# A change to a kernel

A Trainium2 kernel in Tile for eight cores. Each change is traced through the code before it is run; then its result is given, and at the end why.

## The inputs

From the reference program:

~~~python
kernel_name = 'mk_adaln_d1_jaxref_r4_23281b'
_drawn_inputs = setup_float32
def setup_float32(seed: int=0):
    np.random.seed(seed)
    _w = jnp.asarray
    def _L0_attn_setup():
        import jax, jax.numpy as jnp
        import numpy as np
        B, T, C = (64, 64, 256)
        N_HEAD, HEAD_SIZE, KV_RANK = (16, 64, 128)
        BLOCK_SIZE = 64
        key = jax.random.key(0)
        ks = jax.random.split(key, 5)
        HD = N_HEAD * HEAD_SIZE
        def init(k, shape):
            fan_in = shape[0]
            bound = 1.0 / np.sqrt(fan_in)
            return jax.random.uniform(k, shape, jnp.float32, -bound, bound)
        return {'x': jax.random.normal(ks[0], (B, T, C), jnp.float32), 'w_kv_down': init(ks[1], (C, KV_RANK)), 'w_kv_up': init(ks[2], (KV_RANK, 2 * HD)), 'w_q': init(ks[3], (C, HD)), 'w_out': init(ks[4], (HD, C))}
    _L0_attn_in = _L0_attn_setup()
    def _L0_ffn_setup():
        import jax, jax.numpy as jnp
        import numpy as np
        E, K, D, F = (8, 2, 256, 1024)
        EPS = 1e-06
        B, S = (2, 256)
        key = jax.random.key(0)
        ks = jax.random.split(key, 6)
        s_in = 1.0 / np.sqrt(D)
        s_mid = 1.0 / np.sqrt(F)
        return {'x': jax.random.normal(ks[0], (B, S, D), dtype=jnp.float32), 'Wg': jax.random.normal(ks[1], (D, E), dtype=jnp.float32) * s_in, 'gamma': jnp.ones((E, D), dtype=jnp.float32), 'beta': jnp.zeros((E, D), dtype=jnp.float32), 'W1': jax.random.normal(ks[2], (E, D, F), dtype=jnp.float32) * s_in, 'b1': jnp.zeros((E, F), dtype=jnp.float32), 'W2': jax.random.normal(ks[3], (E, F, D), dtype=jnp.float32) * s_mid, 'b2': jnp.zeros((E, D), dtype=jnp.float32)}
    _L0_ffn_in = _L0_ffn_setup()
    _L0_c = _w((lambda *s: np.random.randn(*s).astype(np.float32) * 0.05)(4, 256))
    _L0_wmod = _w((lambda *s: np.random.randn(*s).astype(np.float32) * 0.05)(256, 6 * 256) * 256 ** (-0.5))
    _d = {'L0_attn_x': _L0_attn_in['x'], 'L0_attn_w_kv_down': _L0_attn_in['w_kv_down'], 'L0_attn_w_kv_up': _L0_attn_in['w_kv_up'], 'L0_attn_w_q': _L0_attn_in['w_q'], 'L0_attn_w_out': _L0_attn_in['w_out'], 'L0_ffn_Wg': _L0_ffn_in['Wg'], 'L0_ffn_gamma': _L0_ffn_in['gamma'], 'L0_ffn_beta': _L0_ffn_in['beta'], 'L0_ffn_W1': _L0_ffn_in['W1'], 'L0_ffn_b1': _L0_ffn_in['b1'], 'L0_ffn_W2': _L0_ffn_in['W2'], 'L0_ffn_b2': _L0_ffn_in['b2'], 'L0_c': _L0_c, 'L0_wmod': _L0_wmod}
    _x0 = _d['L0_attn_x']
    _d['L0_attn_x'] = jax.random.normal(jax.random.fold_in(jax.random.key(0), 1), (4, 1024, 256), dtype=_x0.dtype)
    del _x0
    return _d
def setup_float32(seed=0):
    import zlib
    import numpy as np
    out = dict(_drawn_inputs(seed))
    spreads = {'L0_ffn_gamma': (1.0, 0.6),
     'L0_ffn_beta': (0.0, 2.0),
     'L0_ffn_b1': (0.0, 2.0),
     'L0_ffn_b2': (0.0, 2.0)}
    factors = {'L0_attn_w_kv_down': 8.0,
     'L0_attn_w_kv_up': 8.0,
     'L0_attn_w_q': 8.0,
     'L0_attn_w_out': 8.0,
     'L0_ffn_Wg': 6.883,
     'L0_ffn_W1': 8.0,
     'L0_ffn_W2': 6.395}
    for name, (base, spread) in spreads.items():
        noise = np.random.default_rng([zlib.crc32(name.encode()), seed]).standard_normal(out[name].shape)
        drawn = base * np.exp(spread * noise) if base else spread * noise
        out[name] = jnp.asarray(drawn.astype(out[name].dtype))
    for name, factor in factors.items():
        out[name] = (out[name] * factor).astype(out[name].dtype)
    return out
def setup_inputs():
    return {k: jnp.asarray(v).astype(jnp.bfloat16) for k, v in setup_float32(0).items()}
~~~

## The kernel

This version passes the check below. Parts that the changes do not touch are left out, as marked.

~~~python
from contextlib import ExitStack
import numpy as np
import concourse.bass as bass
import concourse.tile as tile
from concourse import mybir
F32 = mybir.dt.float32
F16 = mybir.dt.float16
BF = mybir.dt.bfloat16
U32 = mybir.dt.uint32
AF = mybir.ActivationFunctionType
ALU = mybir.AluOpType
AXX = mybir.AxisListType.X
P = 128
C = 112
def input_shard_spec():
    return {
        "L0_attn_x": (("core_a", "core_b"), None, None),
        "L0_c": (("core_a", "core_b"), None),
    }
def kernel(tc, ins, outs):
    nc = tc.nc
    x = ins["L0_attn_x"]
    out = outs[0]
    pid = nc.sync.partition_id()
    par = pid % 2
    ident_d = nc.inline_tensor(np.eye(P, dtype=np.float32), name="ident_d")
    tri_d = nc.inline_tensor(np.triu(np.ones((P, P), np.float16), 1), name="tri_d")
    pat = np.zeros((64, 2 * P), np.float16)
    for a in range(64):
        pat[a, 0:P] = 1.0 if a == 0 else np.where(np.arange(P) // 2 == a, 32768.0, 0.0)
        pat[a, P:2 * P] = 0.0 if a == 0 else np.where(np.arange(P) % 64 < a, -32768.0, 0.0)
    pat_d = nc.inline_tensor(pat, name="pat_d")
    flag_np = np.ones((8, P), np.float32)
    flag_np[0::2, 0] = 0.0
    flag_d = nc.inline_tensor(flag_np, name="flag_d")
    es = ExitStack()
    with es:
        sb = es.enter_context(tc.sbuf_pool(name="const", bufs=1))
        ps = es.enter_context(tc.psum_pool(name="ps", bufs=1))
        def psS(name):
            return ps.tile([P, 512], F32, name=name, tag="S", bufs=3)
        def psT(name):
            return ps.tile([P, 512], F32, name=name, tag="T", bufs=2)
        def psY(name, dt=F32):
            return ps.tile([P, 512] if dt == F32 else [P, 1024], dt, name=name, tag="Y", bufs=2)
        def psM(name, dt=F32):
            return ps.tile([P, 512] if dt == F32 else [P, 1024], dt, name=name, tag="M", bufs=1)
        es1 = ExitStack()
        at = es1.enter_context(tc.sbuf_pool(name="attn", bufs=1))
        es2 = ExitStack()
        fr = es2.enter_context(tc.sbuf_pool(name="front", bufs=1, side="right"))
        xs_t = [fr.tile([P, 2, 256], BF, name=f"xs{i}") for i in range(4)]
        wmod = fr.tile([P, 2, 1536], BF, name="wmod")
        wq = fr.tile([P, 2, 1024], BF, name="wq")
        wup = fr.tile([P, 2048], BF, name="wup")
        wdn = fr.tile([P, 2, 128], BF, name="wdn")
        vec = sb.tile([P, P], BF, name="vec")
        idf = sb.tile([P, P], F32, name="idf")
        flag = sb.tile([P, 1], F32, name="flag")
        patt = sb.tile([P, 2 * P], F16, name="patt")
        wo = at.tile([P, 8, 256], BF, name="wo")
        wg = sb.tile([P, 2, 8], BF, name="wg")
        b2 = sb.tile([8, 256], BF, name="b2")
        xo = sb.tile([P, 4, 256], BF, name="xo")
        tri = sb.tile([P, P], F16, name="tri")
        nc.scalar.dma_start(out=vec[0:2, :], in_=ins["L0_c"].rearrange("o (k p) -> (o k) p", p=P))
        nc.scalar.dma_start(out=vec[2:18, :], in_=ins["L0_ffn_gamma"].rearrange("e (k p) -> (e k) p", p=P))
        nc.scalar.dma_start(out=vec[18:34, :], in_=ins["L0_ffn_beta"].rearrange("e (k p) -> (e k) p", p=P))
        nc.scalar.dma_start(out=vec[34:98, :], in_=ins["L0_ffn_b1"].rearrange("e (k p) -> (e k) p", p=P))
        nc.sync.dma_start(out=xs_t[0][0:1, 0, :], in_=x[0, 0:1, :])
        nc.sync.dma_start(out=xs_t[0][1:128, 0, :], in_=x[0, bass.ds(par, 127), :])
        nc.sync.dma_start(out=xs_t[0][:, 1, :], in_=x[0, bass.ds(par + 127, 128), :])
        nc.gpsimd.dma_start(out=idf[:], in_=ident_d[:, :])
        nc.scalar.dma_start(out=wmod[:, :, 0:512], in_=ins["L0_wmod"][:, 0:512].rearrange("(k p) f -> p k f", p=P))
        nc.sync.dma_start(out=patt[64:128, :], in_=pat_d[:, :])
        nc.scalar.dma_start(out=wdn[:], in_=ins["L0_attn_w_kv_down"].rearrange("(k p) f -> p k f", p=P))
        nc.sync.dma_start(out=wq[:], in_=ins["L0_attn_w_q"].rearrange("(k p) f -> p k f", p=P))
        nc.scalar.dma_start(out=wup[:], in_=ins["L0_attn_w_kv_up"][:, :])
        nc.sync.dma_start(out=flag[:], in_=flag_d[bass.ds(pid, 1), :].rearrange("o p -> p o"))
        def late_loads():
            nc.sync.dma_start(out=xs_t[1][:], in_=x[0, bass.ds(par + 255, 256), :].rearrange("(k p) c -> p k c", p=P))
            nc.sync.dma_start(out=wmod[:, :, 512:1536], in_=ins["L0_wmod"][:, 512:1536].rearrange("(k p) f -> p k f", p=P))
            nc.sync.dma_start(out=wo[:], in_=ins["L0_attn_w_out"].rearrange("(k p) f -> p k f", p=P))
            for i in range(2, 4):
                nc.sync.dma_start(out=xs_t[i][:], in_=x[0, bass.ds(par + (256 * i - 1), 256), :].rearrange("(k p) c -> p k c", p=P))
            nc.sync.dma_start(
                out=xo[:],
                in_=x[0].rearrange("(i r two) c -> r i two c", two=2, r=P)[:, :, bass.ds(par, 1), :].rearrange("r i o c -> r i (o c)"),
            )
            nc.sync.dma_start(out=tri[:], in_=tri_d[:, :])
            nc.sync.dma_start(out=wg[:], in_=ins["L0_ffn_Wg"].rearrange("(k p) f -> p k f", p=P))
            nc.sync.dma_start(out=b2[:], in_=ins["L0_ffn_b2"][:, :])
        wsrc = fr.tile([P, 512], F16, name="wsrc")
        nc.vector.memset(wsrc[:], 0.0)
        idh = sb.tile([P, P], F16, name="idh")
        idb = sb.tile([P, P], BF, name="idb")
        ones = sb.tile([P, P], F16, name="ones")
        nc.vector.memset(ones[:], 1.0)
        nc.vector.tensor_copy(idb[:], idf[:])
        nc.vector.tensor_copy(idh[:], idf[:])
        mhalf = sb.tile([P, 4], F32, name="mhalf")
        nc.gpsimd.memset(mhalf[:], -0.5)
        neg = sb.tile([P, 512], BF, name="neg")
# ... lines 104 to 106 left out
        iot = sb.tile([P, 8], F32, name="iot")
        nc.gpsimd.iota(iot[:], pattern=[[1, 8]], base=0, channel_multiplier=0, allow_small_or_imprecise_dtypes=True)
        iotC = sb.tile([P, C], F16, name="iotC")
        nc.gpsimd.iota(iotC[:], pattern=[[1, C]], base=-1024, channel_multiplier=0, allow_small_or_imprecise_dtypes=True)
        Pt = at.tile([P, 4, 1024], BF, name="Pt")
        nc.gpsimd.memset(Pt[:, :, 0:64], 0.0)
        def rstd(dst, var, eps):
            nc.gpsimd.tensor_scalar(out=dst, in0=var, scalar1=eps, scalar2=None, op0=ALU.add)
            nc.gpsimd.tensor_tensor(out=dst, in0=dst, in1=mhalf[:, 0:dst.shape[-1]], op=ALU.pow)
        def warm(n, name="warm"):
            w = psT(name)
            for _ in range(n):
                nc.tensor.matmul(w[:], wsrc[:, 0:128], wsrc[:], start=True, stop=True)
        warm(20)
        pv = psM("pv", BF)
        nc.tensor.transpose(pv[:, 0:98], vec[0:98, :], idb[0:98, 0:98])
        vT = sb.tile([P, 98], F32, name="vT")
        nc.vector.tensor_copy(vT[:], pv[:, 0:98])
        sc = sb.tile([P, 2], F32, name="sc")
        nc.scalar.activation(sc[:], vT[:, 0:2], AF.Exp, scale=-1.0)
        nc.vector.tensor_scalar(out=sc[:], in0=sc[:], scalar1=1.0, scalar2=None, op0=ALU.add)
        nc.vector.reciprocal(sc[:], sc[:])
        scb = sb.tile([P, 2], F16, name="scb")
        nc.vector.tensor_tensor(out=scb[:], in0=sc[:], in1=vT[:, 0:2], op=ALU.mult)
        pm = psM("pm")
        for j in range(4):
            for k in range(2):
                nc.tensor.matmul(pm[:, j:j + 1], wmod[:, k, 128 * j:128 * j + 128], scb[:, k:k + 1], start=(k == 0), stop=(k == 1))
        modc = sb.tile([P, 4], F32, name="modc")
        nc.vector.tensor_copy(modc[:, 0:2], pm[:, 0:2])
        nc.vector.tensor_scalar(out=modc[:, 2:4], in0=pm[:, 2:4], scalar1=1.0, scalar2=None, op0=ALU.add)
        modr = sb.tile([P, 4, 256], F32, name="modr")
        ga, sbm, cbm, gb = (modr[:, j, :] for j in range(4))
        wog = at.tile([P, 8, 256], F16, name="wog")
        b2g = sb.tile([8, 256], F16, name="b2g")
        scr = sb.tile([P, 2, P], F16, name="scr")
        def mod_row(j):
            def f():
                s0 = (512, 768, 1024, 1280)[j]
                if j == 0:
                    for k in range(2):
                        nc.gpsimd.tensor_copy(scr[:, k, :], scb[:, k:k + 1].to_broadcast([P, P]))
                pr = psM("pr")
                for k in range(2):
                    nc.tensor.matmul(pr[:, 0:256], scr[:, k, :], wmod[:, k, s0:s0 + 256], start=(k == 0), stop=(k == 1))
                if j in (0, 3):
                    sg = at.tile([P, 256], F32, name="sg")
                    nc.vector.tensor_scalar(out=sg[:], in0=pr[:, 0:256], scalar1=0.0, scalar2=2.0, op0=ALU.is_ge, op1=ALU.mult)
                    nc.scalar.activation(modr[:, j, :], pr[:, 0:256], AF.Abs)
                    nc.gpsimd.tensor_scalar(out=modr[:, j, :], in0=modr[:, j, :], scalar1=0.25, scalar2=None, op0=ALU.max)
                    nc.vector.scalar_tensor_tensor(out=modr[:, j, :], in0=sg[:], scalar=-1.0, in1=modr[:, j, :], op0=ALU.add, op1=ALU.mult)
                elif j == 2:
                    nc.vector.tensor_scalar(out=modr[:, j, :], in0=pr[:, 0:256], scalar1=1.0, scalar2=None, op0=ALU.add)
                else:
                    nc.scalar.copy(modr[:, j, :], pr[:, 0:256])
                if j == 0:
                    for k in range(8):
                        nc.gpsimd.tensor_tensor(out=wog[:, k, :], in0=wo[:, k, :], in1=ga, op=ALU.mult)
                if j == 3:
                    nc.gpsimd.tensor_tensor(out=b2g[:], in0=b2[:], in1=modr[0:8, 3, :], op=ALU.mult)
            return f
        KP = at.tile([P, 8, 1024], F16, name="KP")
        ka = at.tile([P, 16, 1024], F16, name="ka")
        V = at.tile([P, 8, 16, 65], F16, name="V")
        nc.gpsimd.memset(V[:, 1:8, :, 64:65], 1.0)
        qab = [at.tile([P, 8, P], F16, name=f"qa{n}") for n in range(4)]
        for n in range(4):
            nc.vector.tensor_copy(qab[n][64:128, :, :], patt[64:128, P:2 * P].unsqueeze(1).to_broadcast([64, 8, P]))
        mnb = [at.tile([P, 32], F16, name=f"mn{n}") for n in range(2)]
        for n in range(2):
            nc.vector.memset(mnb[n][:], 0.0)
        QPs, qas, ysbs = {}, {}, {}
        def front(i):
            xs = xs_t[i]
            xn = fr.tile([P, 2, 256], F16, name="xn", bufs=2)
            hT = fr.tile([P, 2, 256], F16, name="hT", bufs=2)
            lat = fr.tile([P, 256], F16, name="lat", bufs=2)
            QP = at.tile([P, 8, P], F16, name="QP", bufs=2)
# ... lines 185 to 187 left out
            def f0():
                st = fr.tile([P, 2, 6], F32, name="st", bufs=2)
                mv = fr.tile([P, 2, 2], F32, name="mv", bufs=2)
                rs = fr.tile([P, 2], F32, name="rs", bufs=2)
# ... lines 192 to 195 left out
                for k in range(2):
                    nc.vector.tensor_scalar(out=xn[:, k, :], in0=xs[:, k, :], scalar1=mv[:, k, 0:1], scalar2=rs[:, k:k + 1],
                                            op0=ALU.subtract, op1=ALU.mult)
                for k in range(2):
                    o = 256 * i + 128 * k
                    (nc.vector if i == 0 else nc.gpsimd).tensor_copy(
                        ka[64:128, :, o:o + 128], patt[64:128, 0:P].unsqueeze(1).to_broadcast([64, 16, P]))
            def f1():
                pt = ps.tile([P, 1024], F16, name="pt", tag="S", bufs=3)
                for c in range(2):
                    for k in range(2):
                        nc.tensor.transpose(pt[:, 256 * c + 128 * k:256 * c + 128 * k + 128], xn[:, k, 128 * c:128 * c + 128], idh[:])
                nc.vector.tensor_scalar(out=hT[:, 0, :], in0=pt[:, 0:256], scalar1=modc[:, 2:3], scalar2=modc[:, 0:1], op0=ALU.mult, op1=ALU.add)
                nc.scalar.activation(hT[:, 1, :], pt[:, 256:512], AF.Identity, bias=modc[:, 1:2], scale=modc[:, 3:4])
            def f2():
                pl = psS("pl")
# ... lines 212 to 214 left out
            def fq(g):
                def f():
                    hTo = [hT[:, c, :].rearrange("p (n two) -> p n two", two=2)[:, :, 1] for c in range(2)]
                    pq = psS("pq")
                    for hq in range(4):
                        hp = 4 * g + hq
                        for c in range(2):
                            nc.tensor.matmul(pq[:, 128 * hq:128 * hq + 128], wq[:, c, 128 * hp:128 * hp + 128], hTo[c], start=(c == 0), stop=(c == 1))
                    nc.scalar.mul(QP[:, 4 * g:4 * g + 4, :].rearrange("p h q -> p (h q)"), pq[:], 0.125)
                return f
            def qdma(hf):
                def f():
                    for s in range(2):
                        nc.sync.dma_start(out=qas[i, hf][0:64, s::2, :], in_=QP[64 * s:64 * s + 64, 4 * hf:4 * hf + 4, :])
                return f
            def fk(g):
                def f():
                    pk = psS("pk")
                    for hq in range(2):
                        hp = 2 * g + hq
                        nc.tensor.matmul(pk[:, 256 * hq:256 * hq + 256], wup[:, 128 * hp:128 * hp + 128], lat[:], start=True, stop=True)
                    nc.scalar.copy(KP[:, 2 * g:2 * g + 2, 256 * i:256 * i + 256], pk[:].rearrange("p (h t) -> p h t", h=2))
                    if g % 2 == 1:
                        for s in range(2):
                            nc.sync.dma_start(out=ka[0:64, 4 * (g - 1) + s:4 * g + 4:2, 256 * i:256 * i + 256],
                                              in_=KP[64 * s:64 * s + 64, 2 * g - 2:2 * g + 2, 256 * i:256 * i + 256])
                return f
            def fv(k, n):
                def f():
                    kb = 2 * i + k
                    pvv = psS("pvv")
                    nc.tensor.matmul(pvv[:], lat[:, 128 * k:128 * k + 128], wup[:, 1024 + 512 * n:1536 + 512 * n], start=True, stop=True)
                    src = pvv[:].rearrange("p (h d) -> p h d", d=64)
                    if kb == 0:
                        nc.scalar.activation(V[:, kb, 8 * n:8 * n + 8, 0:64], src, AF.Copy, scale=flag[:, 0:1])
                        if n == 0:
                            nc.vector.tensor_scalar(out=V[:, 0, :, 64], in0=ones[:, 0:16], scalar1=flag[:, 0:1], scalar2=None, op0=ALU.mult)
                    else:
                        nc.scalar.copy(V[:, kb, 8 * n:8 * n + 8, 0:64], src)
                return f
            return [f0, f1, f2, fk(0), fk(1), fq(0), fk(2), fk(3), fq(1)], [qdma(0), qdma(1)] + [fv(k, n) for n in range(2) for k in range(2)]
        def maxp(i, hf):
            n = 256 * (i + 1)
            st = {}
            def pair(j):
                def f():
                    QP = QPs[i]
                    if j == 0:
                        st["mg"] = at.tile([P, 8], F32, name="mg", bufs=3)
                        st["ma"] = at.tile([P, 8], F32, name="ma", bufs=3)
                    mg, ma = st["mg"], st["ma"]
                    hp = 4 * hf + j
                    banks = [(0, n)] if n <= 512 else [(0, n - 512), (n - 512, 512)]
                    for bi, (n0, w) in enumerate(banks):
                        sm = [psS("sm0"), psS("sm1")]
                        for s in range(2):
                            nc.tensor.matmul(sm[s][:, 0:w], QP[64 * s:64 * s + 64, hp, :],
                                             KP[64 * s:64 * s + 64, hp, n0:n0 + w], start=True, stop=True)
                        for s in range(2):
                            h = 2 * j + s
                            if bi + 1 < len(banks):
                                nc.vector.tensor_reduce(out=ma[:, h:h + 1], in_=sm[s][:, 0:w], axis=AXX, op=ALU.max)
                            else:
                                jk = at.tile([P, 512], BF, name="jk", bufs=1)
                                nc.vector.tensor_tensor_reduce(out=jk[:, 0:w], in0=sm[s][:, 0:w], in1=neg[:, 512 - w:512], scale=1.0,
                                                               scalar=(-3e38 if len(banks) == 1 else ma[:, h:h + 1]),
                                                               op0=ALU.add, op1=ALU.max, accum_out=mg[:, h:h + 1])
                return f
            def fin():
                mn = mnb[(2 * i + hf) % 2]
                nc.vector.tensor_scalar(out=mn[:, 0:8], in0=st["mg"][:], scalar1=-1.0, scalar2=None, op0=ALU.mult)
                mt = at.tile([P, 32], F16, name="mt", bufs=2)
                nc.vector.transpose(mt[:], mn[:])
                for a in range(4):
                    nc.sync.dma_start(out=qas[i, hf][64:65, :, 32 * a:32 * a + 32], in_=mt[32 * a:32 * a + 8, :])
            return [pair(j) for j in range(4)] + [fin]
        slot = [0]
        pend = []
        def attn_steps(i, hf):
            if hf == 0:
                ysbs[i] = at.tile([P, 1024], F16, name="ysb", bufs=2)
# ... lines 296 to 298 left out
            def step(hx):
                def f():
# ... lines 301 to 328 left out
                    def pvmm():
                        for u in range(per):
# ... lines 331 to 341 left out
                            if hl == g0 + gn - 1:
                                yv = yp[:, 0:65 * gn].rearrange("p (h d) -> p h d", d=65)
                                rl = at.tile([P, 3], F32, name="rl", bufs=3)
# ... lines 345 to 353 left out
        def flush():
            while pend:
                pend.pop(0)()
        rr = sb.tile([P, 4, 256], F32, name="rr")
        xh = sb.tile([P, 4, 256], F16, name="xh")
        csum = sb.tile([P, 8], F32, name="csum")
        cwh = sb.tile([P, 4, 8], F16, name="cwh")
        selh = sb.tile([P, 4, 8], F16, name="selh")
        posm = sb.tile([P, 4, 8], F32, name="posm")
        cwT = sb.tile([8, 4, P], F16, name="cwT")
        mine = sb.tile([P, 4, 256], BF, name="mine")
        def wg_colsum():
            pg = psM("pgs")
            for c in range(2):
                nc.tensor.matmul(pg[:, 0:8], ones[:], wg[:, c, :], start=(c == 0), stop=(c == 1))
            nc.vector.tensor_copy(csum[:], pg[:, 0:8])
        def post(i):
            st_ = {}
            def p0():
                yT = sb.tile([P, 8, P], F16, name="yT", bufs=1)
                st_["yT"] = yT
                pyt = psM("pyt", F16)
                for c in range(8):
                    nc.tensor.transpose(pyt[:, 128 * c:128 * c + 128], ysbs[i][:, 128 * c:128 * c + 128], idh[:])
                nc.vector.tensor_copy(yT[:].rearrange("p c q -> p (c q)"), pyt[:])
            def p1():
                po = psM("po")
                yT = st_["yT"]
                for c in range(8):
                    nc.tensor.matmul(po[:, 0:256], yT[:, c, :], wog[:, c, :], start=(c == 0), stop=(c == 7))
                x2 = sb.tile([P, 256], F32, name="x2", bufs=2)
                xf = sb.tile([P, 256], F32, name="xf", bufs=2)
                nc.vector.tensor_tensor(out=x2[:], in0=po[:, 0:256], in1=xo[:, i, :], op=ALU.add)
                st = sb.tile([P, 6], F32, name="st2", bufs=2)
                mv = sb.tile([P, 2], F32, name="mv2", bufs=2)
                mv3 = sb.tile([P, 2], F32, name="mv3", bufs=2)
                rs = sb.tile([P, 1], F32, name="rs2", bufs=2)
                rs3 = sb.tile([P, 1], F32, name="rs3", bufs=2)
                sd3 = sb.tile([P, 1], F32, name="sd3", bufs=2)
# ... lines 393 to 397 left out
                st3 = sb.tile([P, 6], F32, name="st3", bufs=2)
# ... lines 399 to 402 left out
                nc.vector.reciprocal(sd3[:], rs3[:])
                nc.gpsimd.tensor_tensor(out=rr[:, i, :], in0=xf[:], in1=gb, op=ALU.mult)
                nc.gpsimd.tensor_tensor(out=rr[:, i, :], in0=rr[:, i, :], in1=x2[:], op=ALU.add)
                st_["mv3"], st_["sd3"] = mv3, sd3
            def p2():
                mv3, sd3 = st_["mv3"], st_["sd3"]
                pxt = psM("pxt", F16)
                for c in range(2):
                    nc.tensor.transpose(pxt[:, 128 * c:128 * c + 128], xh[:, i, 128 * c:128 * c + 128], idh[:])
                xhT = sb.tile([P, 256], F16, name="xhT", bufs=2)
                nc.scalar.copy(xhT[:], pxt[:, 0:256])
                st_["xhT"] = xhT
            def p3():
                mv3, sd3, xhT = st_["mv3"], st_["sd3"], st_["xhT"]
                pg = psM("pg")
                for c in range(2):
                    nc.tensor.matmul(pg[:, 0:8], xhT[:, 128 * c:128 * c + 128], wg[:, c, :], start=(c == 0), stop=(c == 1))
                tmp8 = sb.tile([P, 8], F32, name="tmp8", bufs=2)
                scr8 = sb.tile([P, 8], F32, name="scr8", bufs=2)
                top = sb.tile([P, 8], F32, name="top", bufs=2)
                tix = sb.tile([P, 8], U32, name="tix", bufs=2)
                tixf = sb.tile([P, 2], F32, name="tixf", bufs=2)
                dw = sb.tile([P, 1], F32, name="dw", bufs=2)
                w12 = sb.tile([P, 2], F32, name="w12", bufs=2)
                oh = sb.tile([P, 2, 8], F32, name="oh", bufs=2)
# ... lines 428 to 435 left out
                nc.vector.tensor_tensor(out=selh[:, i, :], in0=oh[:, 0, :], in1=oh[:, 1, :], op=ALU.add)
                nc.vector.tensor_scalar(out=w12[:, 0:1], in0=dw[:], scalar1=1.0, scalar2=None, op0=ALU.add)
                nc.vector.reciprocal(w12[:, 0:1], w12[:, 0:1])
                nc.vector.tensor_tensor(out=w12[:, 1:2], in0=w12[:, 0:1], in1=dw[:], op=ALU.mult)
                nc.vector.tensor_scalar(out=oh[:, 0, :], in0=oh[:, 0, :], scalar1=w12[:, 0:1], scalar2=None, op0=ALU.mult)
                nc.vector.scalar_tensor_tensor(out=cwh[:, i, :], in0=oh[:, 1, :], scalar=w12[:, 1:2], in1=oh[:, 0, :], op0=ALU.mult, op1=ALU.add)
            def p4():
                pp = psM("pp")
                nc.tensor.matmul(pp[:, 0:8], tri[:], selh[:, i, :], start=True, stop=(i % 2 == 0))
                if i % 2 == 1:
                    nc.tensor.matmul(pp[:, 0:8], ones[:], selh[:, i - 1, :], start=False, stop=True)
                nc.vector.scalar_tensor_tensor(out=posm[:, i, :], in0=selh[:, i, :], scalar=-1024.0, in1=pp[:, 0:8], op0=ALU.mult, op1=ALU.add)
            return [p0, p1, p2, p3, p4]
        Sels, SelTs, cwss, ns = {}, {}, {}, {}
        fp = [None]
        ws = {}
        def load_w(pool, e):
            w1 = pool.tile([P, 2, 1024], BF, name=f"w1_{e}")
            w2 = pool.tile([P, 8, 256], BF, name=f"w2_{e}")
            ws[e] = (w1, w2)
            return [lambda: nc.sync.dma_start(out=w1[:], in_=ins["L0_ffn_W1"][e].rearrange("(k p) f -> p k f", p=P)),
                    lambda: nc.sync.dma_start(out=w2[:], in_=ins["L0_ffn_W2"][e].rearrange("(k p) f -> p k f", p=P))]
        def dispatch(b):
            pool = sb if b == 0 else fp[0]
            Sel = sb.tile([P, 2, 8, C], F16, name="Sel", bufs=1)
            nT = pool.tile([P, 8, 2, C], F16, name="nT")
            SelT = pool.tile([C, 8, 2, P], F16, name="SelT")
            cws = sb.tile([C, 8], F32, name="cws", bufs=2)
            Sels[b], ns[b], SelTs[b], cwss[b] = Sel, nT, SelT, cws
            def dsel(eg):
                def f():
                    for t in range(2):
                        for e in range(4 * eg, 4 * eg + 4):
                            (nc.vector if t == 0 else nc.gpsimd).tensor_scalar(out=Sel[:, t, e, :], in0=iotC[:], scalar1=posm[:, 2 * b + t, e:e + 1], scalar2=None, op0=ALU.is_equal)
                return f
            def dg(eg, c):
                def f():
                    pgt = psT("pgt")
                    for t in range(2):
                        nc.tensor.matmul(pgt[:, 0:4 * C], xh[:, 2 * b + t, 128 * c:128 * c + 128],
                                         Sel[:, t, 4 * eg:4 * eg + 4, :].rearrange("p e j -> p (e j)"), start=(t == 0), stop=(t == 1))
                    for q in range(4):
                        e = 4 * eg + q
                        gcol, bcol = vT[:, 2 + 2 * e + c:3 + 2 * e + c], vT[:, 18 + 2 * e + c:19 + 2 * e + c]
                        if q % 2:
                            nc.scalar.activation(nT[:, e, c, :], pgt[:, C * q:C * q + C], AF.Identity, bias=bcol, scale=gcol)
                        else:
                            nc.vector.tensor_scalar(out=nT[:, e, c, :], in0=pgt[:, C * q:C * q + C], scalar1=gcol, scalar2=bcol, op0=ALU.mult, op1=ALU.add)
                return f
            def dt(eq):
                def f():
                    pst = psY("pst", F16)
                    for q in range(4):
                        for t in range(2):
                            nc.tensor.transpose(pst[0:C, 256 * q + 128 * t:256 * q + 128 * t + 128], Sel[:, t, 4 * eq + q, :], idh[:])
                    dst = SelT[:, 4 * eq:4 * eq + 4, :, :].rearrange("p e t q -> p (e t q)")
                    if eq % 2:
                        nc.scalar.copy(dst, pst[0:C, :])
                    else:
                        nc.vector.tensor_copy(dst, pst[0:C, :])
                return f
            def dw():
                pcw = psM("pcw")
                for e in range(8):
                    for t in range(2):
                        nc.tensor.matmul(pcw[0:C, e:e + 1], Sel[:, t, e, :], cwh[:, 2 * b + t, e:e + 1], start=(t == 0), stop=(t == 1))
                nc.vector.tensor_copy(cws[:], pcw[0:C, 0:8])
                pct = psM("pct", F16)
                for t in range(2):
                    nc.tensor.transpose(pct[0:8, 128 * t:128 * t + 128], cwh[:, 2 * b + t, :], idh[:])
                nc.vector.tensor_copy(cwT[:, 2 * b:2 * b + 2, :].rearrange("p t q -> p (t q)"), pct[0:8, 0:256])
            return [dsel(0), dg(0, 0), dg(0, 1), dsel(1), dg(1, 0), dg(1, 1), dw, dt(0), dt(1)]
        def ffn(b):
            nT, SelT, cws = ns[b], SelTs[b], cwss[b]
            ysl = sb.tile([C, 8, 256], F16, name="ysl", bufs=1)
            hids = {}
            def l1(e):
                def f():
                    w1, w2 = ws[e]
                    hid = sb.tile([P, 8, C], F16, name="hid", bufs=2)
                    hids[e] = hid
                    for g in range(2):
                        ph = psS("ph")
                        for q in range(4):
                            fi = 4 * g + q
                            for c in range(2):
                                nc.tensor.matmul(ph[:, C * q:C * q + C], w1[:, c, 128 * fi:128 * fi + 128], nT[:, e, c, :], start=(c == 0), stop=(c == 1))
                        for q in range(4):
                            fi = 4 * g + q
                            bcol = vT[:, 34 + 8 * e + fi:35 + 8 * e + fi]
                            if q % 2 == 0:
                                nc.scalar.activation(hid[:, fi, :], ph[:, C * q:C * q + C], AF.Relu, bias=bcol)
                            else:
                                nc.vector.tensor_scalar(out=hid[:, fi, :], in0=ph[:, C * q:C * q + C], scalar1=bcol, scalar2=0.0, op0=ALU.add, op1=ALU.max)
                return f
            def l2(e):
                def f():
                    w1, w2 = ws[e]
                    pa = psY("pa")
                    for fi in range(8):
                        nc.tensor.matmul(pa[0:C, 0:256], hids[e][:, fi, :], w2[:, fi, :], start=(fi == 0), stop=(fi == 7))
                    nc.vector.scalar_tensor_tensor(out=ysl[:, e, :], in0=pa[0:C, 0:256], scalar=cws[:, e:e + 1], in1=modr[0:C, 3, :], op0=ALU.mult, op1=ALU.mult)
                return f
            def comb(t):
                def f():
                    i = 2 * b + t
                    pc = psY("pc")
                    nc.tensor.matmul(pc[:, 0:256], cwT[:, i, :], b2g[:, :], start=True, stop=False)
                    for e in range(8):
                        nc.tensor.matmul(pc[:, 0:256], SelT[:, e, t, :], ysl[:, e, :], start=False, stop=(e == 7))
                    nc.vector.tensor_tensor(out=mine[:, i, :], in0=pc[:, 0:256], in1=rr[:, i, :], op=ALU.add)
                return f
            return [l1(0)] + [g for e in range(8) for g in ([l1(e + 1)] if e < 7 else []) + [l2(e)]], [comb(0), comb(1)]
        def run(fg, bg):
            done = 0
            for n, f in enumerate(fg):
                f()
                want = (len(bg) * (n + 1) + len(fg) - 1) // len(fg)
                while done < want:
                    bg[done]()
                    done += 1
        def mix(a, b):
            out_, ia, ib = [], 0, 0
            while ia < len(a) or ib < len(b):
                if ib >= len(b) or (ia < len(a) and ia * len(b) <= ib * len(a)):
                    out_.append(a[ia])
                    ia += 1
                else:
                    out_.append(b[ib])
                    ib += 1
            return out_
        wl = [f for e in range(4) for f in load_w(sb, e)]
        mx = {(i, hf): maxp(i, hf) for i in range(4) for hf in range(2)}
        halves = [(i, hf) for i in range(4) for hf in range(2)]
        def ahead(u):
            r = []
            if u + 1 < 8:
                r += mx[halves[u + 1]][2:]
            if u + 2 < 8:
                r += mx[halves[u + 2]][0:2]
            return r
        fa0, fv0 = front(0)
        for f in fa0:
            f()
        late_loads()
        fa1, fv1 = front(1)
        for f in fa1[0:1] + mx[0, 0] + fv0 + mx[0, 1][0:2] + fa1[1:]:
            f()
        run(attn_steps(0, 0), mix(ahead(0), fv1))
        fa2, fv2 = front(2)
        run(attn_steps(0, 1), mix(ahead(1), fa2[0:1] + [mod_row(j) for j in range(4)] + fa2[1:]))
        run(attn_steps(1, 0), mix(ahead(2), fv2 + [wg_colsum] + wl[0:2]))
        fa3, fv3 = front(3)
        run(attn_steps(1, 1), mix(ahead(3), fa3[0:1] + post(0) + fa3[1:] + wl[2:4]))
        run(attn_steps(2, 0), mix(ahead(4), fv3 + wl[4:6]))
        run(attn_steps(2, 1), mix(ahead(5), post(1) + wl[6:8]))
        es2.close()
        w45 = es.enter_context(tc.sbuf_pool(name="w45", bufs=1, side="right", reuse_waits="tile"))
        wl2 = load_w(w45, 4) + load_w(w45, 5)
        run(attn_steps(3, 0), mix(ahead(6), dispatch(0) + wl2))
        f0, c0 = ffn(0)
        run(attn_steps(3, 1), mix(f0[0:8], post(2)))
        flush()
        f0 = f0[8:]
        run(f0[0:3], post(3))
        es1.close()
        fp[0] = es.enter_context(tc.sbuf_pool(name="ffn", bufs=1, reuse_waits="tile"))
# ... lines 603 to 612 left out
        for b in range(2):
            every = gp.tile([P, 8, 512], BF, name=f"every{b}")
# ... lines 615 to 623 left out
~~~

## The check

Each version is built for the chip and then run in the instruction-level simulator with its race detector on. The run must end, and the outputs must be finite and agree with the reference within bounds. A version can fail by a data race, a semaphore race, a deadlock, NaN or inf, wrong values, a read of memory that it has not written, or a refusal by the build. The simulator fills memory that was never written with NaN and refuses most reads of bytes that still belong to an earlier tile. Tile gives a tile its slot at its first write; tiles of one tag take their slots in the order in which the code first writes them, while other ready work may be reordered; a deadlock over slots is found when the kernel is built. The race detector takes semaphore waits and drains, with what follows from them, as order. Queue order serves between TensorE's matmuls and transposes, except in the row-tile case below; on another engine it does not order a compute instruction's write after an earlier compute instruction's read, whatever the distance. It also counts as data races, when nothing orders them, two engines on one PSUM bank and 32-partition quadrant, reads included; two matmuls from different row tiles of one tiling mode into one bank and quadrant; and two Pool instructions in which different Q7 cores both read or both write the same 16 partitions, the cores being counted from each operand's start partition. A wait on an engine's compute instruction covers its earlier compute instructions. Most reads of SBUF or PSUM bytes last written under another tensor's name are refused, padding included.

## Change 1, to the kernel above

~~~diff
--- before.py
+++ after.py
@@ -29,7 +29,8 @@
     for a in range(64):
         pat[a, 0:P] = 1.0 if a == 0 else np.where(np.arange(P) // 2 == a, 32768.0, 0.0)
         pat[a, P:2 * P] = 0.0 if a == 0 else np.where(np.arange(P) % 64 < a, -32768.0, 0.0)
-    pat_d = nc.inline_tensor(pat, name="pat_d")
+    patk_d = nc.inline_tensor(np.tile(pat[:, 0:P], (1, 32)), name="patk_d")
+    patq_d = nc.inline_tensor(np.tile(pat[:, P:2 * P], (1, 8)), name="patq_d")
     flag_np = np.ones((8, P), np.float32)
     flag_np[0::2, 0] = 0.0
     flag_d = nc.inline_tensor(flag_np, name="flag_d")
@@ -37,14 +38,12 @@
     with es:
         sb = es.enter_context(tc.sbuf_pool(name="const", bufs=1))
         ps = es.enter_context(tc.psum_pool(name="ps", bufs=1))
-        def psS(name):
-            return ps.tile([P, 512], F32, name=name, tag="S", bufs=3)
+        def psS(name, dt=F32):
+            return ps.tile([P, 512] if dt == F32 else [P, 1024], dt, name=name, tag="S", bufs=4)
         def psT(name):
             return ps.tile([P, 512], F32, name=name, tag="T", bufs=2)
         def psY(name, dt=F32):
             return ps.tile([P, 512] if dt == F32 else [P, 1024], dt, name=name, tag="Y", bufs=2)
-        def psM(name, dt=F32):
-            return ps.tile([P, 512] if dt == F32 else [P, 1024], dt, name=name, tag="M", bufs=1)
         es1 = ExitStack()
         at = es1.enter_context(tc.sbuf_pool(name="attn", bufs=1))
         es2 = ExitStack()
@@ -57,28 +56,30 @@
         vec = sb.tile([P, P], BF, name="vec")
         idf = sb.tile([P, P], F32, name="idf")
         flag = sb.tile([P, 1], F32, name="flag")
-        patt = sb.tile([P, 2 * P], F16, name="patt")
+        cT = sb.tile([P, 2], BF, name="cT")
         wo = at.tile([P, 8, 256], BF, name="wo")
         wg = sb.tile([P, 2, 8], BF, name="wg")
         b2 = sb.tile([8, 256], BF, name="b2")
         xo = sb.tile([P, 4, 256], BF, name="xo")
         tri = sb.tile([P, P], F16, name="tri")
-        nc.scalar.dma_start(out=vec[0:2, :], in_=ins["L0_c"].rearrange("o (k p) -> (o k) p", p=P))
-        nc.scalar.dma_start(out=vec[2:18, :], in_=ins["L0_ffn_gamma"].rearrange("e (k p) -> (e k) p", p=P))
-        nc.scalar.dma_start(out=vec[18:34, :], in_=ins["L0_ffn_beta"].rearrange("e (k p) -> (e k) p", p=P))
-        nc.scalar.dma_start(out=vec[34:98, :], in_=ins["L0_ffn_b1"].rearrange("e (k p) -> (e k) p", p=P))
+        nc.scalar.dma_start(out=cT[:], in_=ins["L0_c"].rearrange("o (k p) -> p (o k)", p=P))
         nc.sync.dma_start(out=xs_t[0][0:1, 0, :], in_=x[0, 0:1, :])
         nc.sync.dma_start(out=xs_t[0][1:128, 0, :], in_=x[0, bass.ds(par, 127), :])
         nc.sync.dma_start(out=xs_t[0][:, 1, :], in_=x[0, bass.ds(par + 127, 128), :])
         nc.gpsimd.dma_start(out=idf[:], in_=ident_d[:, :])
         nc.scalar.dma_start(out=wmod[:, :, 0:512], in_=ins["L0_wmod"][:, 0:512].rearrange("(k p) f -> p k f", p=P))
-        nc.sync.dma_start(out=patt[64:128, :], in_=pat_d[:, :])
         nc.scalar.dma_start(out=wdn[:], in_=ins["L0_attn_w_kv_down"].rearrange("(k p) f -> p k f", p=P))
+        nc.scalar.dma_start(out=wup[:, 0:1024], in_=ins["L0_attn_w_kv_up"][:, 0:1024])
         nc.sync.dma_start(out=wq[:], in_=ins["L0_attn_w_q"].rearrange("(k p) f -> p k f", p=P))
-        nc.scalar.dma_start(out=wup[:], in_=ins["L0_attn_w_kv_up"][:, :])
+        nc.sync.dma_start(out=xs_t[1][:], in_=x[0, bass.ds(par + 255, 256), :].rearrange("(k p) c -> p k c", p=P))
         nc.sync.dma_start(out=flag[:], in_=flag_d[bass.ds(pid, 1), :].rearrange("o p -> p o"))
+        nc.sync.dma_start(out=wup[:, 1024:2048], in_=ins["L0_attn_w_kv_up"][:, 1024:2048])
         def late_loads():
-            nc.sync.dma_start(out=xs_t[1][:], in_=x[0, bass.ds(par + 255, 256), :].rearrange("(k p) c -> p k c", p=P))
+            for t_ in (wmod[0:1, 0, 512:513], wo[0:1, 0, 0:1], xs_t[2][0:1, 0, 0:1], xs_t[3][0:1, 0, 0:1], xo[0:1, 0, 0:1]):
+                nc.gpsimd.tensor_copy(t_, QPs[0][0:1, 7, 0:1])
+            nc.sync.dma_start(out=vec[2:18, :], in_=ins["L0_ffn_gamma"].rearrange("e (k p) -> (e k) p", p=P))
+            nc.sync.dma_start(out=vec[18:34, :], in_=ins["L0_ffn_beta"].rearrange("e (k p) -> (e k) p", p=P))
+            nc.sync.dma_start(out=vec[34:98, :], in_=ins["L0_ffn_b1"].rearrange("e (k p) -> (e k) p", p=P))
             nc.sync.dma_start(out=wmod[:, :, 512:1536], in_=ins["L0_wmod"][:, 512:1536].rearrange("(k p) f -> p k f", p=P))
             nc.sync.dma_start(out=wo[:], in_=ins["L0_attn_w_out"].rearrange("(k p) f -> p k f", p=P))
             for i in range(2, 4):
@@ -92,6 +93,8 @@
             nc.sync.dma_start(out=b2[:], in_=ins["L0_ffn_b2"][:, :])
         wsrc = fr.tile([P, 512], F16, name="wsrc")
         nc.vector.memset(wsrc[:], 0.0)
+        nc.vector.memset(vec[0:2, :], 0.0)
+        nc.scalar.activation(wsrc[:, 0:1], wsrc[:, 0:1], AF.Exp, scale=0.0)
         idh = sb.tile([P, P], F16, name="idh")
         idb = sb.tile([P, P], BF, name="idb")
         ones = sb.tile([P, P], F16, name="ones")
@@ -111,24 +114,24 @@
         Pt = at.tile([P, 4, 1024], BF, name="Pt")
         nc.gpsimd.memset(Pt[:, :, 0:64], 0.0)
         def rstd(dst, var, eps):
-            nc.gpsimd.tensor_scalar(out=dst, in0=var, scalar1=eps, scalar2=None, op0=ALU.add)
-            nc.gpsimd.tensor_tensor(out=dst, in0=dst, in1=mhalf[:, 0:dst.shape[-1]], op=ALU.pow)
+            nc.gpsimd.tensor_scalar(out=dst, in0=var, scalar1=eps, scalar2=-0.5, op0=ALU.add, op1=ALU.pow)
         def warm(n, name="warm"):
             w = psT(name)
             for _ in range(n):
                 nc.tensor.matmul(w[:], wsrc[:, 0:128], wsrc[:], start=True, stop=True)
         warm(20)
-        pv = psM("pv", BF)
-        nc.tensor.transpose(pv[:, 0:98], vec[0:98, :], idb[0:98, 0:98])
         vT = sb.tile([P, 98], F32, name="vT")
-        nc.vector.tensor_copy(vT[:], pv[:, 0:98])
+        def vec_cols():
+            pv = psY("pv", BF)
+            nc.tensor.transpose(pv[:, 0:98], vec[0:98, :], idb[0:98, 0:98])
+            nc.vector.tensor_copy(vT[:], pv[:, 0:98])
         sc = sb.tile([P, 2], F32, name="sc")
-        nc.scalar.activation(sc[:], vT[:, 0:2], AF.Exp, scale=-1.0)
+        nc.scalar.activation(sc[:], cT[:], AF.Exp, scale=-1.0)
         nc.vector.tensor_scalar(out=sc[:], in0=sc[:], scalar1=1.0, scalar2=None, op0=ALU.add)
         nc.vector.reciprocal(sc[:], sc[:])
         scb = sb.tile([P, 2], F16, name="scb")
-        nc.vector.tensor_tensor(out=scb[:], in0=sc[:], in1=vT[:, 0:2], op=ALU.mult)
-        pm = psM("pm")
+        nc.vector.tensor_tensor(out=scb[:], in0=sc[:], in1=cT[:], op=ALU.mult)
+        pm = psY("pm")
         for j in range(4):
             for k in range(2):
                 nc.tensor.matmul(pm[:, j:j + 1], wmod[:, k, 128 * j:128 * j + 128], scb[:, k:k + 1], start=(k == 0), stop=(k == 1))
@@ -146,7 +149,7 @@
                 if j == 0:
                     for k in range(2):
                         nc.gpsimd.tensor_copy(scr[:, k, :], scb[:, k:k + 1].to_broadcast([P, P]))
-                pr = psM("pr")
+                pr = psY("pr")
                 for k in range(2):
                     nc.tensor.matmul(pr[:, 0:256], scr[:, k, :], wmod[:, k, s0:s0 + 256], start=(k == 0), stop=(k == 1))
                 if j in (0, 3):
@@ -170,8 +173,13 @@
         V = at.tile([P, 8, 16, 65], F16, name="V")
         nc.gpsimd.memset(V[:, 1:8, :, 64:65], 1.0)
         qab = [at.tile([P, 8, P], F16, name=f"qa{n}") for n in range(4)]
-        for n in range(4):
-            nc.vector.tensor_copy(qab[n][64:128, :, :], patt[64:128, P:2 * P].unsqueeze(1).to_broadcast([64, 8, P]))
+        def fillq(n):
+            nc.sync.dma_start(out=qab[n][64:128, :, :].rearrange("p h t -> p (h t)"), in_=patq_d[:, :])
+        def fillk(i):
+            for k in range(2):
+                o = 256 * i + 128 * k
+                for g in range(2):
+                    nc.sync.dma_start(out=ka[64:128, 8 * g:8 * g + 8, o:o + 128], in_=patk_d[:, 2048 * k + 1024 * g:2048 * k + 1024 * g + 1024].rearrange("p (h t) -> p h t", h=8))
         mnb = [at.tile([P, 32], F16, name=f"mn{n}") for n in range(2)]
         for n in range(2):
             nc.vector.memset(mnb[n][:], 0.0)
@@ -196,12 +204,8 @@
                 for k in range(2):
                     nc.vector.tensor_scalar(out=xn[:, k, :], in0=xs[:, k, :], scalar1=mv[:, k, 0:1], scalar2=rs[:, k:k + 1],
                                             op0=ALU.subtract, op1=ALU.mult)
-                for k in range(2):
-                    o = 256 * i + 128 * k
-                    (nc.vector if i == 0 else nc.gpsimd).tensor_copy(
-                        ka[64:128, :, o:o + 128], patt[64:128, 0:P].unsqueeze(1).to_broadcast([64, 16, P]))
             def f1():
-                pt = ps.tile([P, 1024], F16, name="pt", tag="S", bufs=3)
+                pt = psS("pt", F16)
                 for c in range(2):
                     for k in range(2):
                         nc.tensor.transpose(pt[:, 256 * c + 128 * k:256 * c + 128 * k + 128], xn[:, k, 128 * c:128 * c + 128], idh[:])
@@ -233,7 +237,8 @@
                     for hq in range(2):
                         hp = 2 * g + hq
                         nc.tensor.matmul(pk[:, 256 * hq:256 * hq + 256], wup[:, 128 * hp:128 * hp + 128], lat[:], start=True, stop=True)
-                    nc.scalar.copy(KP[:, 2 * g:2 * g + 2, 256 * i:256 * i + 256], pk[:].rearrange("p (h t) -> p h t", h=2))
+                    cpy = nc.vector.tensor_copy if (i < 2 and g % 2 == 0) else nc.scalar.copy
+                    cpy(KP[:, 2 * g:2 * g + 2, 256 * i:256 * i + 256], pk[:].rearrange("p (h t) -> p h t", h=2))
                     if g % 2 == 1:
                         for s in range(2):
                             nc.sync.dma_start(out=ka[0:64, 4 * (g - 1) + s:4 * g + 4:2, 256 * i:256 * i + 256],
@@ -286,7 +291,7 @@
                 mt = at.tile([P, 32], F16, name="mt", bufs=2)
                 nc.vector.transpose(mt[:], mn[:])
                 for a in range(4):
-                    nc.sync.dma_start(out=qas[i, hf][64:65, :, 32 * a:32 * a + 32], in_=mt[32 * a:32 * a + 8, :])
+                    nc.gpsimd.dma_start(out=qas[i, hf][64:65, :, 32 * a:32 * a + 32], in_=mt[32 * a:32 * a + 8, :])
             return [pair(j) for j in range(4)] + [fin]
         slot = [0]
         pend = []
@@ -363,7 +368,7 @@
         cwT = sb.tile([8, 4, P], F16, name="cwT")
         mine = sb.tile([P, 4, 256], BF, name="mine")
         def wg_colsum():
-            pg = psM("pgs")
+            pg = psY("pgs")
             for c in range(2):
                 nc.tensor.matmul(pg[:, 0:8], ones[:], wg[:, c, :], start=(c == 0), stop=(c == 1))
             nc.vector.tensor_copy(csum[:], pg[:, 0:8])
@@ -372,12 +377,12 @@
             def p0():
                 yT = sb.tile([P, 8, P], F16, name="yT", bufs=1)
                 st_["yT"] = yT
-                pyt = psM("pyt", F16)
+                pyt = psY("pyt", F16)
                 for c in range(8):
                     nc.tensor.transpose(pyt[:, 128 * c:128 * c + 128], ysbs[i][:, 128 * c:128 * c + 128], idh[:])
                 nc.vector.tensor_copy(yT[:].rearrange("p c q -> p (c q)"), pyt[:])
             def p1():
-                po = psM("po")
+                po = psY("po")
                 yT = st_["yT"]
                 for c in range(8):
                     nc.tensor.matmul(po[:, 0:256], yT[:, c, :], wog[:, c, :], start=(c == 0), stop=(c == 7))
@@ -406,7 +411,7 @@
                 st_["mv3"], st_["sd3"] = mv3, sd3
             def p2():
                 mv3, sd3 = st_["mv3"], st_["sd3"]
-                pxt = psM("pxt", F16)
+                pxt = psY("pxt", F16)
                 for c in range(2):
                     nc.tensor.transpose(pxt[:, 128 * c:128 * c + 128], xh[:, i, 128 * c:128 * c + 128], idh[:])
                 xhT = sb.tile([P, 256], F16, name="xhT", bufs=2)
@@ -414,7 +419,7 @@
                 st_["xhT"] = xhT
             def p3():
                 mv3, sd3, xhT = st_["mv3"], st_["sd3"], st_["xhT"]
-                pg = psM("pg")
+                pg = psY("pg")
                 for c in range(2):
                     nc.tensor.matmul(pg[:, 0:8], xhT[:, 128 * c:128 * c + 128], wg[:, c, :], start=(c == 0), stop=(c == 1))
                 tmp8 = sb.tile([P, 8], F32, name="tmp8", bufs=2)
@@ -440,7 +445,7 @@
                 nc.vector.tensor_scalar(out=oh[:, 0, :], in0=oh[:, 0, :], scalar1=w12[:, 0:1], scalar2=None, op0=ALU.mult)
                 nc.vector.scalar_tensor_tensor(out=cwh[:, i, :], in0=oh[:, 1, :], scalar=w12[:, 1:2], in1=oh[:, 0, :], op0=ALU.mult, op1=ALU.add)
             def p4():
-                pp = psM("pp")
+                pp = psY("pp")
                 nc.tensor.matmul(pp[:, 0:8], tri[:], selh[:, i, :], start=True, stop=(i % 2 == 0))
                 if i % 2 == 1:
                     nc.tensor.matmul(pp[:, 0:8], ones[:], selh[:, i - 1, :], start=False, stop=True)
@@ -449,12 +454,19 @@
         Sels, SelTs, cwss, ns = {}, {}, {}, {}
         fp = [None]
         ws = {}
-        def load_w(pool, e):
+        def load_w(pool, e, gate=None):
             w1 = pool.tile([P, 2, 1024], BF, name=f"w1_{e}")
             w2 = pool.tile([P, 8, 256], BF, name=f"w2_{e}")
             ws[e] = (w1, w2)
-            return [lambda: nc.sync.dma_start(out=w1[:], in_=ins["L0_ffn_W1"][e].rearrange("(k p) f -> p k f", p=P)),
-                    lambda: nc.sync.dma_start(out=w2[:], in_=ins["L0_ffn_W2"][e].rearrange("(k p) f -> p k f", p=P))]
+            def g1():
+                if gate is not None:
+                    nc.gpsimd.tensor_copy(w1[0:1, 0, 0:1], QPs[gate][0:1, 7, 0:1])
+                nc.sync.dma_start(out=w1[:], in_=ins["L0_ffn_W1"][e].rearrange("(k p) f -> p k f", p=P))
+            def g2():
+                if gate is not None:
+                    nc.gpsimd.tensor_copy(w2[0:1, 0, 0:1], QPs[gate][0:1, 7, 0:1])
+                nc.sync.dma_start(out=w2[:], in_=ins["L0_ffn_W2"][e].rearrange("(k p) f -> p k f", p=P))
+            return [g1, g2]
         def dispatch(b):
             pool = sb if b == 0 else fp[0]
             Sel = sb.tile([P, 2, 8, C], F16, name="Sel", bufs=1)
@@ -495,12 +507,12 @@
                         nc.vector.tensor_copy(dst, pst[0:C, :])
                 return f
             def dw():
-                pcw = psM("pcw")
+                pcw = psY("pcw")
                 for e in range(8):
                     for t in range(2):
                         nc.tensor.matmul(pcw[0:C, e:e + 1], Sel[:, t, e, :], cwh[:, 2 * b + t, e:e + 1], start=(t == 0), stop=(t == 1))
                 nc.vector.tensor_copy(cws[:], pcw[0:C, 0:8])
-                pct = psM("pct", F16)
+                pct = psY("pct", F16)
                 for t in range(2):
                     nc.tensor.transpose(pct[0:8, 128 * t:128 * t + 128], cwh[:, 2 * b + t, :], idh[:])
                 nc.vector.tensor_copy(cwT[:, 2 * b:2 * b + 2, :].rearrange("p t q -> p (t q)"), pct[0:8, 0:256])
@@ -564,37 +576,43 @@
                     out_.append(b[ib])
                     ib += 1
             return out_
-        wl = [f for e in range(4) for f in load_w(sb, e)]
+        wl = [f for e in range(4) for f in load_w(sb, e, 2 + e // 2)]
         mx = {(i, hf): maxp(i, hf) for i in range(4) for hf in range(2)}
-        halves = [(i, hf) for i in range(4) for hf in range(2)]
-        def ahead(u):
-            r = []
-            if u + 1 < 8:
-                r += mx[halves[u + 1]][2:]
-            if u + 2 < 8:
-                r += mx[halves[u + 2]][0:2]
-            return r
         fa0, fv0 = front(0)
         for f in fa0:
             f()
+        fillk(0)
+        fillq(0)
+        fillq(1)
+        for f in mx[0, 0]:
+            f()
+        fa1, fv1 = front(1)
+        for f in fa1[0:1] + fv0 + mx[0, 1] + fa1[1:]:
+            f()
         late_loads()
-        fa1, fv1 = front(1)
-        for f in fa1[0:1] + mx[0, 0] + fv0 + mx[0, 1][0:2] + fa1[1:]:
-            f()
-        run(attn_steps(0, 0), mix(ahead(0), fv1))
+        fillk(1)
+        fillq(2)
+        fillq(3)
+        run(attn_steps(0, 0), mix(mx[1, 0], fv1))
         fa2, fv2 = front(2)
-        run(attn_steps(0, 1), mix(ahead(1), fa2[0:1] + [mod_row(j) for j in range(4)] + fa2[1:]))
-        run(attn_steps(1, 0), mix(ahead(2), fv2 + [wg_colsum] + wl[0:2]))
+        run(attn_steps(0, 1), mix(mx[1, 1], fa2[0:1] + [vec_cols] + [mod_row(j) for j in range(4)] + fa2[1:]))
+        fillk(2)
+        run(attn_steps(1, 0), mix(mx[2, 0], fv2 + [wg_colsum] + wl[0:2]))
+        p0 = post(0)
         fa3, fv3 = front(3)
-        run(attn_steps(1, 1), mix(ahead(3), fa3[0:1] + post(0) + fa3[1:] + wl[2:4]))
-        run(attn_steps(2, 0), mix(ahead(4), fv3 + wl[4:6]))
-        run(attn_steps(2, 1), mix(ahead(5), post(1) + wl[6:8]))
+        run(attn_steps(1, 1), mix(mx[2, 1], fa3[0:1] + p0[0:2] + fa3[1:] + wl[2:4]))
+        fillk(3)
+        run(attn_steps(2, 0), mix(mx[3, 0], p0[2:3] + fv3 + p0[3:] + wl[4:6]))
+        p1 = post(1)
+        run(attn_steps(2, 1), mix(mx[3, 1], p1[0:2] + wl[6:8]))
         es2.close()
         w45 = es.enter_context(tc.sbuf_pool(name="w45", bufs=1, side="right", reuse_waits="tile"))
         wl2 = load_w(w45, 4) + load_w(w45, 5)
-        run(attn_steps(3, 0), mix(ahead(6), dispatch(0) + wl2))
+        d0 = dispatch(0)
+        run(attn_steps(3, 0), p1[2:] + d0 + wl2)
         f0, c0 = ffn(0)
-        run(attn_steps(3, 1), mix(f0[0:8], post(2)))
+        p2 = post(2)
+        run(attn_steps(3, 1), mix(f0[0:8], p2))
         flush()
         f0 = f0[8:]
         run(f0[0:3], post(3))
~~~

### Trace

1. Hunks in order.
 - `pat_d` becomes `patk_d` [64, 4096] and `patq_d` [64, 1024].
 - Tag S goes from 3 to 4 buffers, and tag M is dropped.
 - `patt` goes and `cT` [P, 2] arrives. `L0_c` loads into `cT`, the `wup` load is split in two, and `xs_t[1]` loads earlier.
 - `late_loads` gains five one-element Pool writes read from `QPs[0]`, plus the `vec` loads.
 - `vec[0:2]` is memset, and a dummy Exp runs on `wsrc`.
 - `rstd` becomes one instruction, and `vec_cols` is deferred.
 - psM users move to tag Y.
 - `fillq` and `fillk` replace copies from `patt`.
 - Some `KP` copies move to VectorE, and the `mt` DMAs move to the Pool queue.
 - `load_w` gains gates.
 - The driver order changes and `ahead` is removed.

2. PSUM banks. S 4 + T 2 + Y 2 = 8 banks of 2 KiB; before, 3 + 2 + 2 + 1 = 8. A [P, 1024] F16 or BF tile is 2048 bytes, so one bank. The total fits exactly. No psM call remains in any printed line.

3. Can tag Y deadlock? The accumulator `yp` of the attention steps (partly left out) can stay open while background work takes Y tiles. With `yp` in one slot, `pr`, `pyt`, `po`, `pxt`, `pg`, `pp`, `pcw` and `pct` go through the other. Each is filled by its own matmuls and evacuated by a copy or arithmetic instruction in the same closure, before the next Y tile is written. In `dw`, `pcw` is read by `tensor_copy(cws...)` before `pct` is written. No printed closure holds two Y tiles. Nor does an evacuation need an unfinished `yp`: `pyt` reads `ysbs[0]` during attention (1,1), one whole half after (0,1) was emitted. The groups in `step` itself are unseen; the printed users form no cycle.

4. Constants. `patk_d` repeats the 128-column K pattern 32 times. `fillk` slices start at 2048k + 1024g: 0, 1024, 2048, 3072, the last ending at 4096. Each reshapes to [64, 8, 128], matching `ka[64:128, 8g:8g+8, o:o+128]`. k = 0, 1 and g = 0, 1 cover 16 heads and 256 columns. For i = 3, o is 768 and 896, ending at 1024. `fillq` moves [64, 1024] into 8 × 128. The values equal those `patt` held.

5. Is each fill ahead of its read? `fillk(0)`, `fillq(0)` and `fillq(1)` come before `mx[0,0]`. `fillk(1)`, `fillq(2)` and `fillq(3)` come before `attn_steps(0,0)`, whose background holds `mx[1,0]`. `fillk(2)` comes before (1,0), one whole i early, and `fillk(3)` before (2,0). A danger is `fillq` zeroing row 64 after `fin` has written it. The `qas` mapping is left out; four buffers for eight halves fit i = 0 on 0, 1 and i = 1 on 2, 3, and then each fill precedes the first `fin` on its buffer. The fill is on the SP queue and `fin` on the Pool queue. The Trainium skill says queues do not order DMAs, but Tile puts a semaphore on the overlapping write at row 64.

6. Is the `mt` DMA legal from Pool? It is F16 to F16, plain and SBUF to SBUF, 8 × 32 on both sides, with no transpose. Nothing in it needs HWDGE.

7. Gates. `nc.gpsimd.tensor_copy(t_, QPs[0][0:1, 7, 0:1])` reads head pair 7, written by `fq(1)` in `fa0`. QP has two buffers, so QP(2) takes QP(0)'s slot only at its first write, in `fa2`, after `late_loads`. The five targets are later overwritten by full DMAs, a tracked write after write. `wmod` column 512 lies outside the columns 0:512 that `pm` reads. All operands start at partition 0, so one Q7 core serves both sides, and none is in PSUM.

8. `load_w` gates are `2 + e // 2`: 2, 2, 3, 3. wl[0:2] runs in (1,0) and wl[2:4] in (1,1), reading QP(2), filled in (0,1). wl[4:6] in (2,0) and wl[6:8] in (2,1) read QP(3), filled in (1,1). No QP(4) exists to reclaim QP(2). Does a gated DMA stall the SP queue for good? QP(2) needs `xs_t[2]`, whose load waits only on QP(0), and QP(0) needs only early loads. There is no cycle.

9. `vec`: rows 0:2 come from the memset, rows 2:18, 18:34 and 34:98 from DMAs in `late_loads`. The transpose reads 0:98, all written under that name. `vec_cols` is in the background of (0,1), ahead of `dg` and `l1`, the readers of `vT` columns 2 to 97. Columns 0:2, now zero, have no reader left: `sc` and `scb` use `cT`.

10. `cT` is [128, 2], with c[128k + p] at (p, k), the layout `vT[:, 0:2]` had. The last source dimension is strided, which the Trainium skill's DMA page describes as one descriptor per element: slow, about 256 descriptors, not wrong.

11. Small arithmetic. `rstd` computes (var + eps) to the power −0.5, the same function in one Pool instruction with SBUF operands. The dummy Exp gives `wsrc[:, 0:1]` = 1 after its memset; only `warm` reads `wsrc`, and its result is never read. VectorE may read `pk` from PSUM and write F16 SBUF.

12. Driver order. `mx[0,1]` is complete before (0,0); `mx[1,0]` in (0,0) precedes (1,0); the pattern runs to `mx[3,1]` in (2,1). `mx[2,0]` needs QP(2) and KP up to 768, both complete with `fa2` in (0,1). QP(3) reuses QP(1)'s slot in (1,1); the last readers, `mx[1,1]` and `qdma`, were emitted by (0,1). `wup[:, 1024:2048]` is loaded before `fv0` reads it.

13. Router order. `wg_colsum` in (1,0) precedes p3 of post(0) in (2,0). p3 and p4 of post(1) lead the list `p1[2:] + d0 + wl2`, so `posm`, `selh` and `cwh` for i = 0, 1 exist before `dsel` and `dw`. `mv3`, `sd3` and `xhT` have two buffers and at most two live posts. `yT` has one, read in p1 before the next p0. The driver names `p0`, `p1`, `p2` do not reach the closures inside `post`, which bind their own.

14. Space: `patt` frees 512 bytes per partition and `cT` adds 32, so SBUF does not grow.

15. Weighing: no fault was met. The riskiest new access is the row-64 write of `fin` from the Pool queue after the SP fill, closed by the emission order `fillq(0)` before `mx[0, 0]` and `fillq(2)` before `mx[1, 0]`, which Tile turns into a wait. The remaining doubt is tag Y sharing with the unseen `yp` code. The forecast is that the version passes.

Verdict before the run: it passes the check (chance of passing: 83 in 100).

### Result

The version was refused by the build.

~~~text
AssertionError: tensor_scalar on nc.gpsimd: op0=add and op1=pow must each be one of bypass, add, subtract, mult, max, min, is_equal, is_gt, is_ge, is_le, is_lt, the Pool engine's TENSOR_SCALAR op set (neuron-cc: NCC_IXCG966 "Instruction engine check failed (Pool)"; a bit-vector op pair is a Vector-engine-only form there, NCC_IBIR766). not_equal and the bit-vector ops run on nc.vector.tensor_scalar; divide, pow, mod and abs_max on neither engine's tensor_scalar
~~~

## Trying a fix

The message refuses a `tensor_scalar` on `nc.gpsimd` whose `op0` is add and whose `op1` is pow: pow is outside the Pool engine's `TENSOR_SCALAR` op set, and it names pow as absent from VectorE's `tensor_scalar` as well. The line is in `rstd`, where change 1 fused the addition of `eps` and the power −0.5. Step 11 checked only the arithmetic and the memory of the operands. Before the change, `tensor_scalar` did the add alone and a `tensor_tensor` against `mhalf` did the power, a form that passed the build. A repair has to supply that power outside `tensor_scalar`; moving the line to `nc.vector` would be refused too. `mhalf` is still allocated and filled with −0.5. The other printed Pool `tensor_scalar` calls use only max and is_equal, both in the listed set.

~~~diff
--- before.py
+++ after.py
@@ -115,5 +115,6 @@
         nc.gpsimd.memset(Pt[:, :, 0:64], 0.0)
         def rstd(dst, var, eps):
-            nc.gpsimd.tensor_scalar(out=dst, in0=var, scalar1=eps, scalar2=-0.5, op0=ALU.add, op1=ALU.pow)
+            nc.gpsimd.tensor_scalar(out=dst, in0=var, scalar1=eps, scalar2=None, op0=ALU.add)
+            nc.gpsimd.tensor_tensor(out=dst, in0=dst, in1=mhalf[:, 0:dst.shape[-1]], op=ALU.pow)
         def warm(n, name="warm"):
             w = psT(name)
~~~

The two instructions are those of the passing kernel, with the same operands, and no other printed line gives pow to `tensor_scalar`. The patch adds no tile and no slot, so the bank count of eight and the SBUF total stay. The build stopped early, so the gates, the tag Y sharing with `yp` and the moved DMAs have not been tested yet; a second fault may hide there, though the printed code shows none. Chance of passing: 82 in 100.

The patched version passed the check.

The patched version builds and passes, so the refused pair was the only fault the check met; it was not run on a chip. The patch cures the fault for the check: the build accepts both instructions. It gives up the one-instruction `rstd`, a small part of the change, and keeps the rest. The run tested the gates, the tag Y sharing and the moved DMAs together, so none is proven alone. No other printed place needs mending.

## Why change 1 failed

The deciding rule comes from the message: both operations of a `tensor_scalar` have to be in the set that the engine accepts for that instruction form. Acceptance in another form on the same engine does not carry over. Before the change, the split in `rstd` kept to this rule, with `mhalf` supplying the exponent as a tensor.

On a chip. The build refuses this version, so no program exists and nothing reaches a chip.

The trace in hindsight. Step 11 went wrong. It calls the fused line "the same function in one Pool instruction with SBUF operands". The function is indeed the same, but that says nothing of whether the operation is legal in that form. The removed lines were the clue: they spent a second instruction and a constant tile, `mhalf`, on a power with a constant exponent, which a scalar operand would otherwise serve. The split suggested a restriction without proving it; the list itself is in the message.

The message does not bear on step 7's gates, and the patched version keeps them. Step 3's open doubt about tag Y did not turn into a fault: the patched version has the same sharing and passes. The forecast rested on step 15's "no fault was met", although the operation pair had never been tested for legality.

To carry over. When a change adds a `tensor_scalar`, alters its operations or moves it to another engine, as when two instructions are fused into one, check each of `op0` and `op1` against what that engine accepts in that instruction form: `pow`, accepted by Pool's `tensor_tensor`, is refused in `tensor_scalar` on Pool and VectorE alike.
